# A change to a kernel

A Trainium2 kernel in raw Bass. Each change is traced through the code before it is run; then its result is given, and at the end why.

## The inputs

From the reference program:

~~~python
kernel_name = 'mk_audio_tower_d1_tok_aud1d1024_r4_da87fd'
~~~

The reference program's inputs, by name, type and shape:

~~~text
x: float32 [32, 1024]
L0_tok_W_h: float32 [512, 32]
L0_tok_b_h: float32 [512]
L0_tok_W_o: float32 [256, 512]
L0_tok_b_o: float32 [256]
L0_tok_W_r: float32 [256, 32]
L0_tok_b_r: float32 [256]
L0_attn_Wq: float32 [16, 16]
L0_attn_Wk: float32 [16, 16]
L0_attn_Wv: float32 [16, 16]
L0_attn_W_out: float32 [256, 256]
L0_attn_b_out: float32 [256]
L0_ffn_w_freq_real: float32 [256, 256]
L0_ffn_w_freq_imag: float32 [256, 256]
L0_ffn_bias: float32 [256]
~~~

## The kernel

This version passes the check below. Parts that the changes do not touch are left out, as marked.

~~~python
from contextlib import ExitStack
import concourse.bass as bass
import numpy as np
from concourse import mybir
F32 = mybir.dt.float32
BF16 = mybir.dt.bfloat16
ALU = mybir.AluOpType
ACT = mybir.ActivationFunctionType
AX_X = mybir.AxisListType.X
P = 128
BATCH, LENGTH = 32, 1024
PATCH = 16
TOK = LENGTH // PATCH
TERMS = 6
BIAS = TERMS * PATCH
HID = 512
NC = HID // P
D = 256
HEADS, HD = 16, 16
T = BATCH * TOK // P
GROUP = 4
HALF = D // P
QUADS = 4
EPS = 1e-5
# ... lines 25 to 27 left out
    cosine = np.cos(2 * np.pi * k * n / D)
    sine = np.sin(2 * np.pi * k * n / D)
    sine[0] = np.cos(np.pi * n[0])
# ... lines 31 to 40 left out
FOLDED = np.concatenate([np.arange(P), [P], np.arange(D - 1, P, -1)])
def audio_tower_kernel(nc, a, out):
    with ExitStack() as ctx:
        def sb(name, shape, dtype=F32):
            return ctx.enter_context(nc.sbuf_tensor(name, shape, dtype))
        def sem(name):
            return ctx.enter_context(nc.semaphore(name))
        ident = sb("ident", [P, P])
        ident16 = sb("ident16", [P, P], BF16)
        blocks = sb("blocks", [P, P])
        parity = sb("parity_sb", [P, 4])
        cosine = sb("cosine_sb", [P, D])
        sine = sb("sine_sb", [P, D])
        bh = sb("bh", [P, NC])
        br = sb("br", [P, HALF])
        bo = sb("bo", [P, HALF])
        wf_raw = sb("wf_raw", [P, NC + HALF, 2 * PATCH])
        wb = sb("wb", [P, NC + HALF, PATCH + 1])
        wb_part = [sb(f"wb_part{i}", [P, NC + HALF, PATCH + 1], BF16) for i in range(3)]
        wb_rest = [sb(f"wb_rest{i}", [P, NC + HALF, PATCH + 1]) for i in range(2)]
        w_terms = sb("w_terms", [P, NC + HALF, P], BF16)
        w_termsT = sb("w_termsT", [P, (NC + HALF) * P], BF16)
        wr_termsT = sb("wr_termsT", [P, D], BF16)
        wo_raw = sb("wo_raw", [P, HALF, HID])
        wout_raw = sb("wout_raw", [P, HALF, D])
        woT = sb("woT", [P, NC, D])
        woutT = sb("woutT", [P, HALF, D])
        wqk = sb("wqk", [HD, 3, HD])
        wrep = sb("wrep", [HD, 3, P])
        erep = sb("erep", [HD, P])
        score_w = sb("score_w", [P, P])
        wv_blocks = sb("wv_blocks", [P, P])
# ... lines 73 to 76 left out
        cols = sb("cols", [P, 4, P])
        halfway = sb("halfway", [P, 2, D])
        mix_w = sb("mix_w", [P, HALF, D])
        bout_bc = sb("bout_bc", [P, D])
        fbias_bc = sb("fbias_bc", [P, D])
        xs = sb("xs", [P, T, PATCH])
        x_part = [sb(f"x_part{i}", [P, T, PATCH], BF16) for i in range(3)]
        x_rest = [sb(f"x_rest{i}", [P, T, PATCH]) for i in range(2)]
        x_terms = sb("x_terms", [P, T, P], BF16)
        x_termsT = sb("x_termsT", [P, T * P], BF16)
        hidT = sb("hidT", [P, 2, HID])
        h_all = sb("h_all", [P, T, D])
        hb_all = sb("hb_all", [P, T, D])
        stats1 = sb("stats1", [P, T, 6])
        mv1 = sb("mv1", [P, T, 2])
        ve1 = sb("ve1", [P, T])
        rstd1 = sb("rstd1", [P, T])
        shift1 = sb("shift1", [P, T])
        half_neg = sb("half_neg", [P, T])
        xh = [sb(f"xh{i}", [P, D]) for i in range(2)]
        xblk = [sb(f"xblk{i}", [P, 2, D]) for i in range(2)]
        xT = sb("xT", [P, D])
        xzT = sb("xzT", [P, 2 * HALF, 2, TOK])
        qT = sb("qT", [P, HALF, P])
        rowmax = sb("rowmax", [P, QUADS, 4])
        probs = sb("probs", [P, QUADS, D])
# ... lines 103 to 117 left out
        bank = [ctx.enter_context(nc.psum_tensor(f"bank{i}", [P, 512], F32)) for i in range(8)]
        bank16 = [b[:].bitcast(BF16) for b in bank]
        HID_BANK, MIX_BANK = (0, 1), (5, 6)
        T1_BANK, SIDE_BANK, PROJ_BANK, PV_BANK = 4, 5, 6, 7
        x_loaded, w_loaded, wo_loaded = sem("x_loaded"), sem("w_loaded"), sem("wo_loaded")
        ident_loaded, att_loaded, wout_loaded, freq_loaded, bias_loaded = (
            sem("ident_loaded"), sem("att_loaded"), sem("wout_loaded"), sem("freq_loaded"), sem("bias_loaded"))
        const_set, wb_set, wb_split, x_split = sem("const_set"), sem("wb_set"), sem("wb_split"), sem("x_split")
        w_placed, x_placed = sem("w_placed"), sem("x_placed")
        w_turned, w_copied, x_turned, x_copied = sem("w_turned"), sem("w_copied"), sem("x_turned"), sem("x_copied")
        wo_turned, wo_copied = sem("wo_turned"), sem("wo_copied")
        reps_set, small_done, small_copied = sem("reps_set"), sem("small_done"), sem("small_copied")
        wout_turned, wout_copied, value_done, value_copied = (
            sem("wout_turned"), sem("wout_copied"), sem("value_done"), sem("value_copied"))
        rows_set, cols_set = sem("rows_set"), sem("cols_set")
        halfway_done, halfway_copied, mixw_done, mixw_copied = (
            sem("halfway_done"), sem("halfway_copied"), sem("mixw_done"), sem("mixw_copied"))
        hid_done, silu_done, mix_done = sem("hid_done"), sem("silu_done"), sem("mix_done")
        h_copied, hb_done, stats1_done, mv1_done, ve1_done, rstd1_done, shift1_done = (
# ... lines 137 to 150 left out
        x_tok = a["x"].rearrange("b (n f) -> (b n) f", f=PATCH).rearrange("(t p) f -> p t f", p=P)
        out_tok = out.rearrange("b n d -> (b n) d").rearrange("(t p) d -> p t d", p=P)
        def tile_of(tensor, t):
            return tensor[:, bass.ds(t, 1), :].rearrange("p o n -> p (o n)")
        def first(t, n):
            return isinstance(t, int) and t < n
        def at(i, n):
            return isinstance(i, int) and i == n
        def has(t):
            return not isinstance(t, int) or 0 <= t < T
        X_PARTS = ((0, 0, 3), (1, 3, 2), (2, 5, 1))
        W_PARTS = (0, 1, 2, 0, 1, 0)
        block = ctx.enter_context(nc.Block())
        @block.sync
        def _(sp):
            for g in range(2):
                tiles = slice(g * T // 2, (g + 1) * T // 2)
                sp.dma_start(xs[:, tiles, :], x_tok[:, tiles, :]).then_inc(x_loaded, 16)
            sp.dma_start(wo_raw[:], a["W_o"].rearrange("(c p) i -> p c i", p=P)).then_inc(wo_loaded, 16)
            for i, name in enumerate(("Wq", "Wk", "Wv")):
                sp.dma_start(wqk[:, i, :], a[name]).then_inc(att_loaded, 16)
            sp.dma_start(blocks[:], a["head_blocks"]).then_inc(att_loaded, 16)
            sp.dma_start(parity[:], a["parity"]).then_inc(att_loaded, 16)
            for name, dst in (("wr", fr), ("wi", fi)):
                sp.dma_start(dst[:], a[name].rearrange("(c p) n -> p c n", p=P)).then_inc(freq_loaded, 16)
            def store(t, par):
                sp.wait_ge(y_set, t + 1)
                sp.dma_start(tile_of(out_tok, t), y[par][:]).then_inc(y_stored[par], 16)
            with sp.Fori(0, T // 2) as u:
                store(2 * u, 0)
                store(2 * u + 1, 1)
            for par in range(2):
                sp.wait_ge(y_stored[par], 16 * (T // 2))
        @block.scalar
        def _(act):
            act.dma_start(wf_raw[:, 0:NC, :], a["W_h"].rearrange("(p c) f -> p c f", p=P)).then_inc(w_loaded, 16)
            act.dma_start(wf_raw[:, NC:, :], a["W_r"].rearrange("(p c) f -> p c f", p=P)).then_inc(w_loaded, 16)
            act.dma_start(bh[:], a["b_h"].rearrange("(p c) -> p c", p=P)).then_inc(w_loaded, 16)
            act.dma_start(br[:], a["b_r"].rearrange("(p c) -> p c", p=P)).then_inc(w_loaded, 16)
            act.dma_start(bo[:], a["b_o"].rearrange("(p c) -> p c", p=P)).then_inc(w_loaded, 16)
            act.dma_start(ident[:], a["identity"]).then_inc(ident_loaded, 16)
            act.dma_start(bout_bc[:], a["b_out"].partition_broadcast(P)).then_inc(bias_loaded, 16)
            act.dma_start(cosine[:], a["cosine"]).then_inc(freq_loaded, 16)
            act.dma_start(sine[:], a["sine"]).then_inc(freq_loaded, 16)
            act.dma_start(wout_raw[:], a["W_out"].rearrange("(c p) i -> p c i", p=P)).then_inc(wout_loaded, 16)
            act.dma_start(fbias_bc[:], a["bias"].partition_broadcast(P)).then_inc(bias_loaded, 16)
            act.wait_ge(const_set, 3)
            for part, slot, n in X_PARTS:
                act.wait_ge(x_split, 1 + 2 * part)
                nc.scalar.activation(
                    x_terms[:, :, slot * PATCH:(slot + n) * PATCH].rearrange("p t (n f) -> p t n f", n=n),
                    x_part[part][:].unsqueeze(2).to_broadcast([P, T, n, PATCH]), ACT.Copy).then_inc(x_placed, 1)
            for c in range(NC):
                act.wait_ge(wo_turned, c + 1)
                nc.scalar.activation(woT[:, c, :], bank[2 + c][:, 0:D], ACT.Copy).then_inc(wo_copied, 1)
            for c in range(HALF):
                act.wait_ge(wout_turned, c + 1)
                nc.scalar.activation(woutT[:, c, :], bank[2 + c][:, 0:D], ACT.Copy).then_inc(wout_copied, 1)
            for g in range(2):
                act.wait_ge(x_turned, g + 1)
                nc.scalar.activation(x_termsT[:, g * 1024:(g + 1) * 1024], bank16[6 + g], ACT.Copy).then_inc(x_copied, 1)
            def silu(t, par):
                act.wait_ge(hid_done, t + 1)
                if not first(t, 2):
                    act.wait_ge(mix_done, t - 1)
                nc.scalar.activation(hidT[:, par, :], bank[HID_BANK[par]][:], ACT.Silu).then_inc(silu_done, 1)
            def copy_h(t, par):
                act.wait_ge(mix_done, t + 1)
                nc.scalar.activation(tile_of(h_all, t), bank[MIX_BANK[par]][:, 0:D], ACT.Copy).then_inc(h_copied, 1)
            silu(0, 0)
            silu(1, 1)
            for c in range(HALF):
                act.wait_ge(value_done, c + 1)
                nc.scalar.activation(value_w[:, c, :], bank[2 + c][:, D:2 * D], ACT.Copy).then_inc(value_copied, 1)
            copy_h(0, 0)
            silu(2, 0)
            copy_h(1, 1)
            with act.Fori(1, T // 2 - 1) as u:
                silu(2 * u + 1, 1)
                copy_h(2 * u, 0)
                silu(2 * u + 2, 0)
                copy_h(2 * u + 1, 1)
            def normalize(t, par):
                act.wait_ge(shift1_done, (t // (T // 2) + 1) if isinstance(t, int) else 2)
                if not first(t, 2):
                    act.wait_ge(xblk_same, t - 1)
                    act.wait_ge(xblk_crossed, t - 1)
                nc.scalar.activation(xh[par][:], tile_of(h_all, t), ACT.Identity,
                                     bias=shift1[:, bass.ds(t, 1)], scale=rstd1[:, bass.ds(t, 1)]).then_inc(xh_set, 1)
            def spread_inverse(t):
                act.wait_ge(inv_done, t + 1)
                for half in range(HALF):
                    last = nc.scalar.activation(
                        inv_rows[:, half, :, :].rearrange("p (q e) d -> p q e d", e=2),
                        inv_sum[:, :, half, :].unsqueeze(3).to_broadcast([P, QUADS, 2, HD]), ACT.Copy)
                last.then_inc(inv_spread, 1)
            def exponent(t, j):
                act.wait_ge(shifted, QUADS * t + j + 1)
                nc.scalar.activation(probs[:, j, :], probs[:, j, :], ACT.Exp).then_inc(exp_done, 1)
            def copy_side(lo, hi, n):
                act.wait_ge(side_turned, n)
                nc.scalar.activation(sideT[:, lo:hi], bank[SIDE_BANK][:, lo:hi], ACT.Copy).then_inc(side_copied, 1)
            def copy_x(t):
                act.wait_ge(x1_turned, t + 1)
                nc.scalar.activation(xT[:], bank[T1_BANK][:, 0:D], ACT.Copy).then_inc(xT_copied, 1)
                for e in range(2):
                    nc.scalar.activation(xzT[:, :, e, :], bank[T1_BANK][:, 0:D].rearrange("p (g k) -> p g k", k=TOK),
                                         ACT.Copy, scale=parity[:, e:e + 1]).then_inc(xzT_copied, 1)
            def copy_q(t):
                act.wait_ge(q_done, t + 1)
                nc.scalar.activation(qT[:].rearrange("p a t -> p (a t)"), bank[PV_BANK][:, 0:D],
                                     ACT.Copy).then_inc(q_copied, 1)
            def copy_p(t, part):
                act.wait_ge(p_turned, 2 * t + part + 1)
                nc.scalar.activation(pT[:, 4 * part:4 * part + 4, :].rearrange("p a t -> p (a t)"),
                                     bank[(SIDE_BANK, T1_BANK)[part]][:], ACT.Copy).then_inc(p_copied, 1)
            def copy_halfway():
                act.wait_ge(halfway_done, 2)
                nc.scalar.activation(halfway[:].rearrange("p c n -> p (c n)"), bank[PROJ_BANK][:],
                                     ACT.Copy).then_inc(halfway_copied, 1)
            def copy_mix_weights():
                act.wait_ge(mixw_done, HALF)
                nc.scalar.activation(mix_w[:].rearrange("p c n -> p (c n)"), bank[SIDE_BANK][:],
                                     ACT.Copy, scale=1.0 / D).then_inc(mixw_copied, 1)
            def step(i, par):
                if has(i):
                    spread_inverse(i)
                if has(i + 2):
                    normalize(i + 2, par)
                if has(i) or has(i - 1):
                    copy_side(0 if has(i - 1) else D, 2 * D if has(i) else D, i + 1)
                if has(i + 1):
                    exponent(i + 1, 0)
                    exponent(i + 1, 1)
                if has(i + 2):
                    copy_x(i + 2)
                if has(i + 1):
                    exponent(i + 1, 2)
                    exponent(i + 1, 3)
                if at(i, -1):
                    copy_halfway()
                if at(i, 0):
                    copy_mix_weights()
                if has(i + 2):
                    copy_q(i + 2)
                if has(i + 1):
                    copy_p(i + 1, 0)
                    copy_p(i + 1, 1)
# ... lines 299 to 308 left out
                step(2 * u, 0)
                step(2 * u + 1, 1)
            for i in range(T - 2, T + 1):
                step(i, i % 2)
        @block.gpsimd
        def _(pool):
            nc.gpsimd.memset(w_terms[:], 0.0).then_inc(const_set, 1)
            nc.gpsimd.memset(x_terms[:, :, BIAS + 3:P], 0.0).then_inc(const_set, 1)
            nc.gpsimd.memset(x_terms[:, :, BIAS:BIAS + 3], 1.0).then_inc(const_set, 1)
            nc.gpsimd.memset(half_neg[:], -0.5).then_inc(const_set, 1)
            for i in range(2):
                nc.gpsimd.memset(xblk[i][:], 0.0).then_inc(const_set, 1)
            pool.wait_ge(const_set, 6)
            pool.wait_ge(bias_loaded, 32)
            def residual_bias(g):
                tiles = slice(GROUP * g, GROUP * (g + 1))
                pool.wait_ge(h_copied, GROUP * (g + 1))
                nc.gpsimd.tensor_tensor(hb_all[:, tiles, :], h_all[:, tiles, :],
                                        bout_bc[:].unsqueeze(1).to_broadcast([P, GROUP, D]),
                                        ALU.add).then_inc(hb_done, 1)
            def inv_std1(half):
                tiles = slice(T // 2 * half, T // 2 * (half + 1))
                pool.wait_ge(ve1_done, half + 1)
                nc.gpsimd.tensor_tensor(rstd1[:, tiles], ve1[:, tiles], half_neg[:, tiles],
                                        ALU.pow).then_inc(rstd1_done, 1)
# ... lines 334 to 336 left out
            residual_bias(2)
            def halve_sums(t, part):
                quads = slice(2 * part, 2 * part + 2)
                pr = probs[:, quads, :].rearrange("p q (h s k) -> p (q h) s k", s=2, k=TOK // 2)
                nc.gpsimd.tensor_tensor(half_sums[:, quads, :, :].rearrange("p q h k -> p (q h) k"),
                                        pr[:, :, 0, :], pr[:, :, 1, :], ALU.add).then_inc(half_sums_done, 1)
            def place_same(par):
                for b in range(2):
                    last = nc.gpsimd.tensor_scalar(
                        xblk[par][:, b, :].rearrange("p (g e d) -> p g e d", e=2, d=HD)[:, :, b, :],
                        xh[par][:].rearrange("p (g e d) -> p g e d", e=2, d=HD)[:, :, b, :],
                        parity[:, 2 + b:3 + b], 1.0, ALU.mult, ALU.mult)
                last.then_inc(xblk_same, 1)
            def inv_std2(t):
                pool.wait_ge(ve2_done, t + 1)
                if not first(t, 1):
                    pool.wait_ge(xh2_set, t)
                nc.gpsimd.tensor_tensor(rstd2[:], ve2[:], half_neg[:, 0:1], ALU.pow).then_inc(rstd2_done, 1)
            def add_bias(t, par):
                if not first(t, 2):
                    pool.wait_ge(y_set, t - 1)
                nc.gpsimd.tensor_tensor(h2b[par][:], h2[:], fbias_bc[:], ALU.add).then_inc(h2b_done, 1)
            def step(i, par):
                if has(i + 1):
                    pool.wait_ge(exp_done, QUADS * (i + 1) + 2)
                    if not first(i + 1, 1):
                        pool.wait_ge(sums_done, i + 1)
                    halve_sums(i + 1, 0)
                    if has(i + 2):
                        pool.wait_ge(xh_set, i + 3)
                        if has(i):
                            pool.wait_ge(pv_done, i + 1)
                    pool.wait_ge(exp_done, QUADS * (i + 1) + 4)
                    halve_sums(i + 1, 1)
                if has(i + 2):
                    place_same(par)
                if has(i):
                    inv_std2(i)
                    add_bias(i, par)
            pool.wait_ge(xh_set, 1)
            place_same(0)
            step(-1, 1)
# ... lines 379 to 388 left out
        def _(dve):
            dve.wait_ge(w_loaded, 80)
            nc.vector.tensor_copy(wb[:, :, 0:PATCH], wf_raw[:, :, 0:PATCH]).then_inc(wb_set, 1)
            nc.vector.tensor_reduce(wb[:, :, PATCH], wf_raw[:, :, PATCH:], AX_X, ALU.add).then_inc(wb_set, 1)
            nc.vector.tensor_tensor(br[:], br[:], bo[:], ALU.add).then_inc(wb_set, 1)
            dve.wait_ge(wb_set, 3)
            nc.vector.tensor_tensor(wb[:, 0:NC, PATCH], wb[:, 0:NC, PATCH], bh[:], ALU.add).then_inc(wb_set, 1)
            nc.vector.tensor_tensor(wb[:, NC:, PATCH], wb[:, NC:, PATCH], br[:], ALU.add).then_inc(wb_set, 1)
            def split(src, part, rest, done):
                nc.vector.tensor_copy(part[0][:], src[:]).then_inc(done, 1)
                dve.wait_ge(done, 1)
                nc.vector.tensor_tensor(rest[0][:], src[:], part[0][:], ALU.subtract).then_inc(done, 1)
                dve.wait_ge(done, 2)
                nc.vector.tensor_copy(part[1][:], rest[0][:]).then_inc(done, 1)
                dve.wait_ge(done, 3)
                nc.vector.tensor_tensor(rest[1][:], rest[0][:], part[1][:], ALU.subtract).then_inc(done, 1)
                dve.wait_ge(done, 4)
                nc.vector.tensor_copy(part[2][:], rest[1][:]).then_inc(done, 1)
            dve.wait_ge(wb_set, 5)
            split(wb, wb_part, wb_rest, wb_split)
            dve.wait_ge(x_loaded, 32)
            split(xs, x_part, x_rest, x_split)
            dve.wait_ge(wb_split, 5)
            dve.wait_ge(const_set, 1)
            for slot, part in enumerate(W_PARTS):
                nc.vector.tensor_copy(w_terms[:, :, slot * PATCH:(slot + 1) * PATCH], wb_part[part][:, :, 0:PATCH])
            for part in range(3):
                last = nc.vector.tensor_copy(w_terms[:, :, BIAS + part], wb_part[part][:, :, PATCH])
            last.then_inc(w_placed, 1)
            dve.wait_ge(ident_loaded, 16)
            nc.vector.tensor_copy(ident16[:], ident[:]).then_inc(w_placed, 1)
            dve.wait_ge(att_loaded, 80)
            nc.vector.tensor_copy(wrep[:].rearrange("p i (r d) -> p i r d", d=HD),
                                  wqk[:].unsqueeze(2).to_broadcast([HD, 3, P // HD, HD])).then_inc(reps_set, 1)
            nc.vector.tensor_copy(erep[:].rearrange("p (r d) -> p r d", d=HD),
                                  ident[0:HD, 0:HD].unsqueeze(1).to_broadcast([HD, P // HD, HD])).then_inc(reps_set, 1)
            dve.wait_ge(w_turned, 1)
            nc.vector.tensor_copy(w_termsT[:, 0:HID], bank16[0][:, 0:HID]).then_inc(w_copied, 1)
            dve.wait_ge(w_turned, 2)
            nc.vector.tensor_copy(wr_termsT[:].rearrange("f (p c) -> f c p", c=HALF),
                                  bank16[1][:, 0:D].rearrange("f (c p) -> f c p", c=HALF)).then_inc(w_copied, 1)
            dve.wait_ge(small_done, 1)
            nc.vector.scalar_tensor_tensor(score_w[:], bank[0][:, 0:P], float(D) ** -0.5, blocks[:],
                                           ALU.mult, ALU.mult).then_inc(small_copied, 1)
            dve.wait_ge(small_done, 2)
            nc.vector.tensor_tensor(wv_blocks[:], bank[1][:, 0:P], blocks[:], ALU.mult).then_inc(small_copied, 1)
            dve.wait_ge(freq_loaded, 64)
            nc.vector.tensor_tensor(rows[:, 0, :], fr[:, 0, :], fr[:, 1, :], ALU.add).then_inc(rows_set, 1)
            nc.vector.tensor_tensor(rows[:, 1, :], fi[:, 0, :], fi[:, 1, :], ALU.subtract).then_inc(rows_set, 1)
            nc.vector.tensor_tensor(rows[:, 2, :], fi[:, 0, :], fi[:, 1, :], ALU.add).then_inc(rows_set, 1)
            nc.vector.tensor_tensor(rows[:, 3, :], fr[:, 1, :], fr[:, 0, :], ALU.subtract).then_inc(rows_set, 1)
            dve.wait_ge(rows_set, 4)
            nc.vector.tensor_copy(rows[0:1, 0, :], fr[0:1, 0, :]).then_inc(rows_set, 1)
# ... lines 442 to 452 left out
            def statistics(half):
                with dve.Fori(T // 2 * half, T // 2 * (half + 1)) as t:
                    dve.wait_ge(h_copied, t + 1)
                    nc.vector.bn_stats(tile_of(stats1, t), tile_of(h_all, t)).then_inc(stats1_done, 1)
            def variance1(half):
                tiles = slice(T // 2 * half, T // 2 * (half + 1))
                dve.wait_ge(stats1_done, T // 2 * (half + 1))
                for t in range(T // 2 * half, T // 2 * (half + 1)):
                    nc.vector.bn_aggr(mv1[:, t, :], stats1[:, t, :]).then_inc(mv1_done, 1)
                dve.wait_ge(mv1_done, T // 2 * (half + 1))
                nc.vector.tensor_scalar(ve1[:, tiles], mv1[:, tiles, 1], EPS, None, ALU.add).then_inc(ve1_done, 1)
            def mean_shift(half):
                tiles = slice(T // 2 * half, T // 2 * (half + 1))
                dve.wait_ge(rstd1_done, half + 1)
                nc.vector.scalar_tensor_tensor(shift1[:, tiles], mv1[:, tiles, 0], -1.0, rstd1[:, tiles],
                                               ALU.mult, ALU.mult).then_inc(shift1_done, 1)
            statistics(0)
            variance1(0)
            mean_shift(0)
            statistics(1)
            def place_crossed(t, par):
                dve.wait_ge(xh_set, t + 1)
                for b in range(2):
                    e = 1 - b
                    last = nc.vector.tensor_copy(
                        xblk[par][TOK * e:TOK * e + TOK, b, :].rearrange("p (g e d) -> p g e d", e=2, d=HD)[:, :, e, :],
                        xh[par][TOK * b:TOK * b + TOK, :].rearrange("p (g e d) -> p g e d", e=2, d=HD)[:, :, e, :])
                last.then_inc(xblk_crossed, 1)
            def maximum(t, j):
                dve.wait_ge(scores_done, QUADS * t + j + 1)
                nc.vector.tensor_reduce(rowmax[:, j, :], bank[j][:, 0:D].rearrange("p (h k) -> p h k", k=TOK),
                                        AX_X, ALU.max).then_inc(max_done, 1)
            def shift(t, j):
                dve.wait_ge(max_done, QUADS * t + j + 1)
                nc.vector.tensor_tensor(probs[:, j, :].rearrange("p (h k) -> p h k", k=TOK),
                                        bank[j][:, 0:D].rearrange("p (h k) -> p h k", k=TOK),
                                        rowmax[:, j, :].unsqueeze(2).to_broadcast([P, 4, TOK]),
                                        ALU.subtract).then_inc(shifted, 1)
            def divide(t):
                dve.wait_ge(side_copied, t + 1)
                dve.wait_ge(pv_done, t + 1)
                nc.vector.tensor_tensor(onT[:].rearrange("p a t -> p (a t)"), bank[PV_BANK][:, 0:D],
                                        sideT[:, D:2 * D], ALU.mult).then_inc(on_set, 1)
            def finish(t, par):
                dve.wait_ge(h2b_done, t + 1)
                if not first(t, 2):
                    dve.wait_ge(y_stored[par], 16 * (t // 2) if isinstance(t, int) else (t - par) * 8)
                dve.wait_ge(freq_done, t + 1)
                nc.vector.tensor_tensor(y[par][:], bank[SIDE_BANK][:, 0:D], h2b[par][:], ALU.add).then_inc(y_set, 1)
            def residual(t):
                if not first(t, 1):
                    dve.wait_ge(h2b_done, t)
                dve.wait_ge(proj_done, t + 1)
                nc.vector.tensor_tensor(h2[:], bank[PROJ_BANK][:, 0:D], tile_of(hb_all, t), ALU.add).then_inc(h2_done, 1)
                dve.wait_ge(h2_done, t + 1)
                nc.vector.bn_stats(stats2[:], h2[:]).then_inc(stats2_done, 1)
                dve.wait_ge(stats2_done, t + 1)
            def variance(t):
                nc.vector.bn_aggr(mv2[:], stats2[:]).then_inc(mv2_done, 1)
                dve.wait_ge(mv2_done, t + 1)
                nc.vector.tensor_scalar(ve2[:], mv2[:, 1:2], EPS, None, ALU.add).then_inc(ve2_done, 1)
            def inverse_sums(t):
                dve.wait_ge(half_sums_done, 2 * t + 2)
                nc.vector.tensor_reduce(sums[:].rearrange("p q a e -> p (q a e)"),
                                        half_sums[:].rearrange("p q h k -> p (q h) k"), AX_X,
                                        ALU.add).then_inc(sums_done, 1)
                dve.wait_ge(sums_done, t + 1)
                nc.vector.reciprocal(inv_sum[:], sums[:]).then_inc(inv_done, 1)
            def norm2(t):
                dve.wait_ge(rstd2_done, t + 1)
                nc.vector.tensor_scalar(xh2[:], h2[:], mv2[:, 0:1], rstd2[:, 0:1],
                                        ALU.subtract, ALU.mult).then_inc(xh2_set, 1)
            def step(i, par):
                if has(i - 1):
                    finish(i - 1, 1 - par)
                if has(i):
                    residual(i)
                if has(i + 2):
                    place_crossed(i + 2, par)
                if has(i):
                    variance(i)
                if has(i + 1):
                    inverse_sums(i + 1)
                if has(i):
                    norm2(i)
                if has(i + 2):
                    maximum(i + 2, 0)
                if has(i + 2):
                    maximum(i + 2, 1)
                    shift(i + 2, 0)
                    maximum(i + 2, 2)
                    shift(i + 2, 1)
                    maximum(i + 2, 3)
                if has(i + 1):
                    divide(i + 1)
                if has(i + 2):
                    shift(i + 2, 2)
                    shift(i + 2, 3)
            dve.wait_ge(const_set, 6)
            step(-2, 0)
            variance1(1)
            step(-1, 1)
            mean_shift(1)
            dve.wait_ge(hb_done, T // GROUP)
            for i in range(0, 2):
                step(i, i % 2)
            with dve.Fori(1, T // 2 - 1) as u:
                step(2 * u, 0)
                step(2 * u + 1, 1)
            for i in range(T - 2, T + 1):
                step(i, i % 2)
        @block.tensor
        def _(pe):
            pe.wait_ge(w_placed, 2)
            for c in range(NC):
                last = pe.transpose(bank16[0][:, c * P:(c + 1) * P], w_terms[:, c, :], ident16[:])
            last.then_inc(w_turned, 1)
            for c in range(HALF):
                last = pe.transpose(bank16[1][:, c * P:(c + 1) * P], w_terms[:, NC + c, :], ident16[:])
            last.then_inc(w_turned, 1)
            pe.wait_ge(wo_loaded, 16)
            for c in range(NC):
                for k in range(HALF):
                    last = pe.transpose(bank[2 + c][:, k * P:(k + 1) * P], wo_raw[:, k, bass.ds(c, P, step=NC)],
                                        ident[:])
                last.then_inc(wo_turned, 1)
            pe.wait_ge(x_placed, 3)
            for t in range(T):
                last = pe.transpose(bank16[6 + t // 8][:, t % 8 * P:(t % 8 + 1) * P], x_terms[:, t, :], ident16[:])
                if t % 8 == 7:
                    last.then_inc(x_turned, 1)
            pe.wait_ge(reps_set, 2)
            pe.wait_ge(w_copied, 2)
            pe.matmul(bank[0][:, 0:P], wrep[:, 0, :], wrep[:, 1, :], start=True, stop=True).then_inc(small_done, 1)
            pe.matmul(bank[1][:, 0:P], erep[:], wrep[:, 2, :], start=True, stop=True).then_inc(small_done, 1)
            pe.wait_ge(wout_loaded, 16)
            pe.wait_ge(wo_copied, NC)
            for c in range(HALF):
                for k in range(HALF):
                    last = pe.transpose(bank[2 + c][:, k * P:(k + 1) * P], wout_raw[:, k, c * P:(c + 1) * P], ident[:])
                last.then_inc(wout_turned, 1)
            pe.wait_ge(small_copied, 2)
            pe.wait_ge(x_copied, 2)
            def hidden(t, par):
                if not first(t, 2):
                    pe.wait_ge(silu_done, t - 1)
                for c in range(NC):
                    last = pe.matmul(bank[HID_BANK[par]][:, c * P:(c + 1) * P], w_termsT[:, c * P:(c + 1) * P],
                                     x_termsT[:, bass.ds(t * P, P)], start=True, stop=True)
                last.then_inc(hid_done, 1)
            def mix(t, par):
                pe.wait_ge(silu_done, t + 1)
                if not first(t, 2):
                    pe.wait_ge(h_copied, t - 1)
                for c in range(NC):
                    pe.matmul(bank[MIX_BANK[par]][:, 0:D], hidT[:, par, c * P:(c + 1) * P], woT[:, c, :],
                              start=(c == 0), stop=False)
                pe.matmul(bank[MIX_BANK[par]][:, 0:D], x_termsT[:, bass.ds(t * P, P)], wr_termsT[:],
                          start=False, stop=True).then_inc(mix_done, 1)
            hidden(0, 0)
            hidden(1, 1)
            pe.wait_ge(wout_copied, HALF)
            for c in range(HALF):
                pe.matmul(bank[2 + c][:, D:2 * D], wv_blocks[:], woutT[:, c, :], start=True, stop=True).then_inc(value_done, 1)
            mix(0, 0)
            hidden(2, 0)
            mix(1, 1)
            with pe.Fori(1, T // 2 - 1) as u:
                hidden(2 * u + 1, 1)
                mix(2 * u, 0)
                hidden(2 * u + 2, 0)
                mix(2 * u + 1, 1)
            def scores(t):
                for j in range(QUADS):
# ... lines 627 to 662 left out
            def mix_freq(t):
                pe.wait_ge(side_copied, t + 2)
                for half in range(HALF):
                    last = pe.matmul(bank[SIDE_BANK][:, 0:D], sideT[:, half * P:(half + 1) * P], mix_w[:, half, :],
                                     start=(half == 0), stop=(half == HALF - 1))
                last.then_inc(freq_done, 1)
# ... lines 669 to 676 left out
            def turn_x(t, par):
# ... lines 678 to 683 left out
                last.then_inc(x1_turned, 1)
            def turn_p(t, part):
                pe.wait_ge(exp_done, QUADS * t + 2 * part + 2)
                if part == 0 and at(t, 1):
                    pe.wait_ge(mixw_copied, 1)
# ... lines 689 to 705 left out
            def rows_spectrum():
                pe.wait_ge(cols_set, 4)
                for c in range(2):
                    pe.matmul(bank[PROJ_BANK][:, c * D:(c + 1) * D], cols[:, 2 * c, :], cosine[:], start=True, stop=False)
                    pe.matmul(bank[PROJ_BANK][:, c * D:(c + 1) * D], cols[:, 2 * c + 1, :], sine[:], start=False,
                              stop=True).then_inc(halfway_done, 1)
            def cols_spectrum():
                pe.wait_ge(halfway_copied, 1)
                pe.wait_ge(side_copied, 1)
                for c in range(HALF):
                    pe.matmul(bank[SIDE_BANK][:, c * D:(c + 1) * D], halfway[:, 0, c * P:(c + 1) * P], cosine[:],
                              start=True, stop=False)
                    pe.matmul(bank[SIDE_BANK][:, c * D:(c + 1) * D], halfway[:, 1, c * P:(c + 1) * P], sine[:],
                              start=False, stop=True).then_inc(mixw_done, 1)
            def step(i, par):
                if has(i + 1):
                    pe.wait_ge(xzT_copied, 2 * (i + 2))
                    pe.wait_ge(q_copied, i + 2)
                    scores(i + 1)
                if has(i) or has(i - 1):
                    side(i)
                if has(i):
                    weigh(i, par)
                if has(i + 2):
                    turn_x(i + 2, par)
                if at(i, -1):
                    rows_spectrum()
                if at(i, 0):
                    cols_spectrum()
                if has(i - 1):
                    mix_freq(i - 1)
                if has(i):
                    project(i)
                if has(i + 2):
                    query(i + 2)
                if has(i + 1):
                    turn_p(i + 1, 0)
                    turn_p(i + 1, 1)
# ... lines 744 to 758 left out
_INS = {
# ... lines 760 to 764 left out
def kernel(**inputs):
# ... lines 766 to 773 left out
    for short, v in data.items():
        v = np.ascontiguousarray(v)
        arrays[f"in_{short}"] = v
        args[short] = nc.dram_tensor(f"in_{short}", v.shape, mybir.dt.from_np(v.dtype), kind="ExternalInput").ap()
    out = nc.dram_tensor("out_0", (BATCH, TOK, D), F32, kind="ExternalOutput").ap()
# ... lines 779 to 782 left out
~~~

## The check

Each version is built for the chip and then run in the instruction-level simulator with its race detector on. The run must end, and the outputs must be finite and agree with the reference within bounds. A version can fail by a data race, a semaphore race, a deadlock, NaN or inf, wrong values, a read of memory that it has not written, or a refusal by the build. The simulator fills memory that was never written with NaN and refuses most reads of bytes that still belong to an earlier tile.

## Change 1, to the kernel above

~~~diff
--- before.py
+++ after.py
@@ -12,7 +12,8 @@
 PATCH = 16
 TOK = LENGTH // PATCH
 TERMS = 6
-BIAS = TERMS * PATCH
+TERM = PATCH + 1
+STACK = TERMS * TERM
 HID = 512
 NC = HID // P
 D = 256
@@ -55,9 +56,8 @@
         br = sb("br", [P, HALF])
         bo = sb("bo", [P, HALF])
         wf_raw = sb("wf_raw", [P, NC + HALF, 2 * PATCH])
-        wb = sb("wb", [P, NC + HALF, PATCH + 1])
-        wb_part = [sb(f"wb_part{i}", [P, NC + HALF, PATCH + 1], BF16) for i in range(3)]
-        wb_rest = [sb(f"wb_rest{i}", [P, NC + HALF, PATCH + 1]) for i in range(2)]
+        wb = sb("wb", [P, NC + HALF, TERM])
+        wb_rest = [sb(f"wb_rest{i}", [P, NC + HALF, TERM]) for i in range(2)]
         w_terms = sb("w_terms", [P, NC + HALF, P], BF16)
         w_termsT = sb("w_termsT", [P, (NC + HALF) * P], BF16)
         wr_termsT = sb("wr_termsT", [P, D], BF16)
@@ -80,7 +80,6 @@
         bout_bc = sb("bout_bc", [P, D])
         fbias_bc = sb("fbias_bc", [P, D])
         xs = sb("xs", [P, T, PATCH])
-        x_part = [sb(f"x_part{i}", [P, T, PATCH], BF16) for i in range(3)]
         x_rest = [sb(f"x_rest{i}", [P, T, PATCH]) for i in range(2)]
         x_terms = sb("x_terms", [P, T, P], BF16)
         x_termsT = sb("x_termsT", [P, T * P], BF16)
@@ -93,6 +92,7 @@
         rstd1 = sb("rstd1", [P, T])
         shift1 = sb("shift1", [P, T])
         half_neg = sb("half_neg", [P, T])
+        warm = sb("warm", [P, 1])
         xh = [sb(f"xh{i}", [P, D]) for i in range(2)]
         xblk = [sb(f"xblk{i}", [P, 2, D]) for i in range(2)]
         xT = sb("xT", [P, D])
@@ -122,8 +122,10 @@
         x_loaded, w_loaded, wo_loaded = sem("x_loaded"), sem("w_loaded"), sem("wo_loaded")
         ident_loaded, att_loaded, wout_loaded, freq_loaded, bias_loaded = (
             sem("ident_loaded"), sem("att_loaded"), sem("wout_loaded"), sem("freq_loaded"), sem("bias_loaded"))
-        const_set, wb_set, wb_split, x_split = sem("const_set"), sem("wb_set"), sem("wb_split"), sem("x_split")
-        w_placed, x_placed = sem("w_placed"), sem("x_placed")
+        const_set, wb_set, ident16_set = sem("const_set"), sem("wb_set"), sem("ident16_set")
+        w_placed, w_rest_set, x_placed, x_rest_set = (
+            sem("w_placed"), sem("w_rest_set"), sem("x_placed"), sem("x_rest_set"))
+        x_late_copied = sem("x_late_copied")
         w_turned, w_copied, x_turned, x_copied = sem("w_turned"), sem("w_copied"), sem("x_turned"), sem("x_copied")
         wo_turned, wo_copied = sem("wo_turned"), sem("wo_copied")
         reps_set, small_done, small_copied = sem("reps_set"), sem("small_done"), sem("small_copied")
@@ -158,21 +160,27 @@
             return isinstance(i, int) and i == n
         def has(t):
             return not isinstance(t, int) or 0 <= t < T
-        X_PARTS = ((0, 0, 3), (1, 3, 2), (2, 5, 1))
-        W_PARTS = (0, 1, 2, 0, 1, 0)
+        X_SLOTS = (slice(0, 3), slice(3, 5), slice(5, 6))
+        W_SLOTS = (slice(1, 6, 2), slice(2, 5, 2), slice(0, 1))
+        x_slots = x_terms[:, :, 0:STACK].rearrange("p t (n f) -> p t n f", f=TERM)
+        w_slots = w_terms[:, :, 0:STACK].rearrange("p c (n f) -> p c n f", f=TERM)
         block = ctx.enter_context(nc.Block())
         @block.sync
         def _(sp):
-            for g in range(2):
-                tiles = slice(g * T // 2, (g + 1) * T // 2)
-                sp.dma_start(xs[:, tiles, :], x_tok[:, tiles, :]).then_inc(x_loaded, 16)
+            sp.dma_start(xs[:], x_tok).then_inc(x_loaded, 16)
+            sp.dma_start(ident[:], a["identity"]).then_inc(ident_loaded, 16)
             sp.dma_start(wo_raw[:], a["W_o"].rearrange("(c p) i -> p c i", p=P)).then_inc(wo_loaded, 16)
             for i, name in enumerate(("Wq", "Wk", "Wv")):
                 sp.dma_start(wqk[:, i, :], a[name]).then_inc(att_loaded, 16)
             sp.dma_start(blocks[:], a["head_blocks"]).then_inc(att_loaded, 16)
             sp.dma_start(parity[:], a["parity"]).then_inc(att_loaded, 16)
+            sp.dma_start(wout_raw[:], a["W_out"].rearrange("(c p) i -> p c i", p=P)).then_inc(wout_loaded, 16)
+            sp.dma_start(bout_bc[:], a["b_out"].partition_broadcast(P)).then_inc(bias_loaded, 16)
             for name, dst in (("wr", fr), ("wi", fi)):
                 sp.dma_start(dst[:], a[name].rearrange("(c p) n -> p c n", p=P)).then_inc(freq_loaded, 16)
+            sp.dma_start(cosine[:], a["cosine"]).then_inc(freq_loaded, 16)
+            sp.dma_start(sine[:], a["sine"]).then_inc(freq_loaded, 16)
+            sp.dma_start(fbias_bc[:], a["bias"].partition_broadcast(P)).then_inc(bias_loaded, 16)
             def store(t, par):
                 sp.wait_ge(y_set, t + 1)
                 sp.dma_start(tile_of(out_tok, t), y[par][:]).then_inc(y_stored[par], 16)
@@ -188,27 +196,22 @@
             act.dma_start(bh[:], a["b_h"].rearrange("(p c) -> p c", p=P)).then_inc(w_loaded, 16)
             act.dma_start(br[:], a["b_r"].rearrange("(p c) -> p c", p=P)).then_inc(w_loaded, 16)
             act.dma_start(bo[:], a["b_o"].rearrange("(p c) -> p c", p=P)).then_inc(w_loaded, 16)
-            act.dma_start(ident[:], a["identity"]).then_inc(ident_loaded, 16)
-            act.dma_start(bout_bc[:], a["b_out"].partition_broadcast(P)).then_inc(bias_loaded, 16)
-            act.dma_start(cosine[:], a["cosine"]).then_inc(freq_loaded, 16)
-            act.dma_start(sine[:], a["sine"]).then_inc(freq_loaded, 16)
-            act.dma_start(wout_raw[:], a["W_out"].rearrange("(c p) i -> p c i", p=P)).then_inc(wout_loaded, 16)
-            act.dma_start(fbias_bc[:], a["bias"].partition_broadcast(P)).then_inc(bias_loaded, 16)
-            act.wait_ge(const_set, 3)
-            for part, slot, n in X_PARTS:
-                act.wait_ge(x_split, 1 + 2 * part)
-                nc.scalar.activation(
-                    x_terms[:, :, slot * PATCH:(slot + n) * PATCH].rearrange("p t (n f) -> p t n f", n=n),
-                    x_part[part][:].unsqueeze(2).to_broadcast([P, T, n, PATCH]), ACT.Copy).then_inc(x_placed, 1)
-            for c in range(NC):
+            act.wait_ge(const_set, 1)
+            nc.scalar.activation(warm[:], half_neg[:, 0:1], ACT.Silu)
+            act.wait_ge(x_loaded, 16)
+            for part, src in enumerate((xs, *x_rest)):
+                n = X_SLOTS[part].stop - X_SLOTS[part].start
+                if part > 0:
+                    act.wait_ge(x_rest_set, part)
+                nc.scalar.activation(x_slots[:, :, X_SLOTS[part], 0:PATCH],
+                                     src[:].unsqueeze(2).to_broadcast([P, T, n, PATCH]), ACT.Copy).then_inc(x_placed, 1)
+            for g in range(2):
+                act.wait_ge(x_turned, g + 1)
+                nc.scalar.activation(x_termsT[:, g * HID:(g + 1) * HID], bank16[6 + g][:, 0:HID],
+                                     ACT.Copy).then_inc(x_copied, 1)
+            for c in range(2, NC):
                 act.wait_ge(wo_turned, c + 1)
                 nc.scalar.activation(woT[:, c, :], bank[2 + c][:, 0:D], ACT.Copy).then_inc(wo_copied, 1)
-            for c in range(HALF):
-                act.wait_ge(wout_turned, c + 1)
-                nc.scalar.activation(woutT[:, c, :], bank[2 + c][:, 0:D], ACT.Copy).then_inc(wout_copied, 1)
-            for g in range(2):
-                act.wait_ge(x_turned, g + 1)
-                nc.scalar.activation(x_termsT[:, g * 1024:(g + 1) * 1024], bank16[6 + g], ACT.Copy).then_inc(x_copied, 1)
             def silu(t, par):
                 act.wait_ge(hid_done, t + 1)
                 if not first(t, 2):
@@ -219,10 +222,10 @@
                 nc.scalar.activation(tile_of(h_all, t), bank[MIX_BANK[par]][:, 0:D], ACT.Copy).then_inc(h_copied, 1)
             silu(0, 0)
             silu(1, 1)
+            copy_h(0, 0)
             for c in range(HALF):
                 act.wait_ge(value_done, c + 1)
                 nc.scalar.activation(value_w[:, c, :], bank[2 + c][:, D:2 * D], ACT.Copy).then_inc(value_copied, 1)
-            copy_h(0, 0)
             silu(2, 0)
             copy_h(1, 1)
             with act.Fori(1, T // 2 - 1) as u:
@@ -312,13 +315,16 @@
                 step(i, i % 2)
         @block.gpsimd
         def _(pool):
-            nc.gpsimd.memset(w_terms[:], 0.0).then_inc(const_set, 1)
-            nc.gpsimd.memset(x_terms[:, :, BIAS + 3:P], 0.0).then_inc(const_set, 1)
-            nc.gpsimd.memset(x_terms[:, :, BIAS:BIAS + 3], 1.0).then_inc(const_set, 1)
             nc.gpsimd.memset(half_neg[:], -0.5).then_inc(const_set, 1)
+            nc.gpsimd.memset(w_terms[:, :, STACK:P], 0.0).then_inc(const_set, 1)
+            nc.gpsimd.memset(x_terms[:, :, STACK:P], 0.0).then_inc(const_set, 1)
+            nc.gpsimd.memset(x_slots[:, :, 0:3, PATCH], 1.0).then_inc(const_set, 1)
+            nc.gpsimd.memset(x_slots[:, :, 3:TERMS, PATCH], 0.0).then_inc(const_set, 1)
             for i in range(2):
                 nc.gpsimd.memset(xblk[i][:], 0.0).then_inc(const_set, 1)
-            pool.wait_ge(const_set, 6)
+            pool.wait_ge(ident_loaded, 16)
+            nc.gpsimd.tensor_copy(ident16[:], ident[:]).then_inc(ident16_set, 1)
+            pool.wait_ge(const_set, 7)
             pool.wait_ge(bias_loaded, 32)
             def residual_bias(g):
                 tiles = slice(GROUP * g, GROUP * (g + 1))
@@ -394,29 +400,29 @@
             dve.wait_ge(wb_set, 3)
             nc.vector.tensor_tensor(wb[:, 0:NC, PATCH], wb[:, 0:NC, PATCH], bh[:], ALU.add).then_inc(wb_set, 1)
             nc.vector.tensor_tensor(wb[:, NC:, PATCH], wb[:, NC:, PATCH], br[:], ALU.add).then_inc(wb_set, 1)
-            def split(src, part, rest, done):
-                nc.vector.tensor_copy(part[0][:], src[:]).then_inc(done, 1)
-                dve.wait_ge(done, 1)
-                nc.vector.tensor_tensor(rest[0][:], src[:], part[0][:], ALU.subtract).then_inc(done, 1)
-                dve.wait_ge(done, 2)
-                nc.vector.tensor_copy(part[1][:], rest[0][:]).then_inc(done, 1)
-                dve.wait_ge(done, 3)
-                nc.vector.tensor_tensor(rest[1][:], rest[0][:], part[1][:], ALU.subtract).then_inc(done, 1)
-                dve.wait_ge(done, 4)
-                nc.vector.tensor_copy(part[2][:], rest[1][:]).then_inc(done, 1)
+            def place_w(part, src):
+                n = len(range(*W_SLOTS[part].indices(TERMS)))
+                nc.vector.tensor_copy(w_slots[:, :, W_SLOTS[part], :],
+                                      src[:].unsqueeze(2).to_broadcast([P, NC + HALF, n, TERM])).then_inc(w_placed, 1)
+            def w_remainder(part, src):
+                dve.wait_ge(w_placed, part + 1)
+                nc.vector.tensor_tensor(wb_rest[part][:], src[:], w_slots[:, :, W_SLOTS[part].start, :],
+                                        ALU.subtract).then_inc(w_rest_set, 1)
+            def x_remainder(part, src):
+                dve.wait_ge(x_placed, part + 1)
+                nc.vector.tensor_tensor(x_rest[part][:], src[:], x_slots[:, :, X_SLOTS[part].start, 0:PATCH],
+                                        ALU.subtract).then_inc(x_rest_set, 1)
             dve.wait_ge(wb_set, 5)
-            split(wb, wb_part, wb_rest, wb_split)
-            dve.wait_ge(x_loaded, 32)
-            split(xs, x_part, x_rest, x_split)
-            dve.wait_ge(wb_split, 5)
-            dve.wait_ge(const_set, 1)
-            for slot, part in enumerate(W_PARTS):
-                nc.vector.tensor_copy(w_terms[:, :, slot * PATCH:(slot + 1) * PATCH], wb_part[part][:, :, 0:PATCH])
-            for part in range(3):
-                last = nc.vector.tensor_copy(w_terms[:, :, BIAS + part], wb_part[part][:, :, PATCH])
-            last.then_inc(w_placed, 1)
-            dve.wait_ge(ident_loaded, 16)
-            nc.vector.tensor_copy(ident16[:], ident[:]).then_inc(w_placed, 1)
+            place_w(0, wb)
+            w_remainder(0, wb)
+            x_remainder(0, xs)
+            dve.wait_ge(w_rest_set, 1)
+            place_w(1, wb_rest[0])
+            w_remainder(1, wb_rest[0])
+            dve.wait_ge(x_rest_set, 1)
+            x_remainder(1, x_rest[0])
+            dve.wait_ge(w_rest_set, 2)
+            place_w(2, wb_rest[1])
             dve.wait_ge(att_loaded, 80)
             nc.vector.tensor_copy(wrep[:].rearrange("p i (r d) -> p i r d", d=HD),
                                   wqk[:].unsqueeze(2).to_broadcast([HD, 3, P // HD, HD])).then_inc(reps_set, 1)
@@ -427,11 +433,19 @@
             dve.wait_ge(w_turned, 2)
             nc.vector.tensor_copy(wr_termsT[:].rearrange("f (p c) -> f c p", c=HALF),
                                   bank16[1][:, 0:D].rearrange("f (c p) -> f c p", c=HALF)).then_inc(w_copied, 1)
+            for c in range(2):
+                dve.wait_ge(wo_turned, c + 1)
+                nc.vector.tensor_copy(woT[:, c, :], bank[2 + c][:, 0:D]).then_inc(wo_copied, 1)
+            dve.wait_ge(x_turned, 3)
+            nc.vector.tensor_copy(x_termsT[:, 2 * HID:], bank16[7]).then_inc(x_late_copied, 1)
             dve.wait_ge(small_done, 1)
-            nc.vector.scalar_tensor_tensor(score_w[:], bank[0][:, 0:P], float(D) ** -0.5, blocks[:],
+            nc.vector.scalar_tensor_tensor(score_w[:], bank[4][:, 0:P], float(D) ** -0.5, blocks[:],
                                            ALU.mult, ALU.mult).then_inc(small_copied, 1)
             dve.wait_ge(small_done, 2)
-            nc.vector.tensor_tensor(wv_blocks[:], bank[1][:, 0:P], blocks[:], ALU.mult).then_inc(small_copied, 1)
+            nc.vector.tensor_tensor(wv_blocks[:], bank[4][:, P:2 * P], blocks[:], ALU.mult).then_inc(small_copied, 1)
+            for c in range(HALF):
+                dve.wait_ge(wout_turned, c + 1)
+                nc.vector.tensor_copy(woutT[:, c, :], bank[2 + c][:, 0:D]).then_inc(wout_copied, 1)
             dve.wait_ge(freq_loaded, 64)
             nc.vector.tensor_tensor(rows[:, 0, :], fr[:, 0, :], fr[:, 1, :], ALU.add).then_inc(rows_set, 1)
             nc.vector.tensor_tensor(rows[:, 1, :], fi[:, 0, :], fi[:, 1, :], ALU.subtract).then_inc(rows_set, 1)
@@ -548,7 +562,7 @@
                 if has(i + 2):
                     shift(i + 2, 2)
                     shift(i + 2, 3)
-            dve.wait_ge(const_set, 6)
+            dve.wait_ge(const_set, 7)
             step(-2, 0)
             variance1(1)
             step(-1, 1)
@@ -563,10 +577,20 @@
                 step(i, i % 2)
         @block.tensor
         def _(pe):
-            pe.wait_ge(w_placed, 2)
+            def turn_stacks(t0, n, to):
+                for t in range(t0, t0 + n):
+                    last = pe.transpose(bank16[to][:, (t - t0) * P:(t - t0 + 1) * P], x_terms[:, t, :], ident16[:])
+                last.then_inc(x_turned, 1)
+            pe.wait_ge(ident_loaded, 16)
+            pe.wait_ge(const_set, 5)
+            pe.wait_ge(ident16_set, 1)
+            pe.wait_ge(w_placed, 3)
             for c in range(NC):
                 last = pe.transpose(bank16[0][:, c * P:(c + 1) * P], w_terms[:, c, :], ident16[:])
             last.then_inc(w_turned, 1)
+            pe.wait_ge(x_placed, 3)
+            turn_stacks(0, 4, 6)
+            turn_stacks(4, 4, 7)
             for c in range(HALF):
                 last = pe.transpose(bank16[1][:, c * P:(c + 1) * P], w_terms[:, NC + c, :], ident16[:])
             last.then_inc(w_turned, 1)
@@ -576,23 +600,6 @@
                     last = pe.transpose(bank[2 + c][:, k * P:(k + 1) * P], wo_raw[:, k, bass.ds(c, P, step=NC)],
                                         ident[:])
                 last.then_inc(wo_turned, 1)
-            pe.wait_ge(x_placed, 3)
-            for t in range(T):
-                last = pe.transpose(bank16[6 + t // 8][:, t % 8 * P:(t % 8 + 1) * P], x_terms[:, t, :], ident16[:])
-                if t % 8 == 7:
-                    last.then_inc(x_turned, 1)
-            pe.wait_ge(reps_set, 2)
-            pe.wait_ge(w_copied, 2)
-            pe.matmul(bank[0][:, 0:P], wrep[:, 0, :], wrep[:, 1, :], start=True, stop=True).then_inc(small_done, 1)
-            pe.matmul(bank[1][:, 0:P], erep[:], wrep[:, 2, :], start=True, stop=True).then_inc(small_done, 1)
-            pe.wait_ge(wout_loaded, 16)
-            pe.wait_ge(wo_copied, NC)
-            for c in range(HALF):
-                for k in range(HALF):
-                    last = pe.transpose(bank[2 + c][:, k * P:(k + 1) * P], wout_raw[:, k, c * P:(c + 1) * P], ident[:])
-                last.then_inc(wout_turned, 1)
-            pe.wait_ge(small_copied, 2)
-            pe.wait_ge(x_copied, 2)
             def hidden(t, par):
                 if not first(t, 2):
                     pe.wait_ge(silu_done, t - 1)
@@ -609,14 +616,30 @@
                               start=(c == 0), stop=False)
                 pe.matmul(bank[MIX_BANK[par]][:, 0:D], x_termsT[:, bass.ds(t * P, P)], wr_termsT[:],
                           start=False, stop=True).then_inc(mix_done, 1)
+            pe.wait_ge(w_copied, 1)
+            pe.wait_ge(x_copied, 1)
             hidden(0, 0)
+            pe.wait_ge(w_copied, 2)
             hidden(1, 1)
+            pe.wait_ge(x_copied, 2)
+            turn_stacks(8, 8, 7)
+            pe.wait_ge(wo_copied, NC)
+            pe.wait_ge(reps_set, 2)
+            pe.matmul(bank[4][:, 0:P], wrep[:, 0, :], wrep[:, 1, :], start=True, stop=True).then_inc(small_done, 1)
+            pe.matmul(bank[4][:, P:2 * P], erep[:], wrep[:, 2, :], start=True, stop=True).then_inc(small_done, 1)
+            pe.wait_ge(wout_loaded, 16)
+            for c in range(HALF):
+                for k in range(HALF):
+                    last = pe.transpose(bank[2 + c][:, k * P:(k + 1) * P], wout_raw[:, k, c * P:(c + 1) * P], ident[:])
+                last.then_inc(wout_turned, 1)
+            mix(0, 0)
+            pe.wait_ge(small_copied, 2)
             pe.wait_ge(wout_copied, HALF)
             for c in range(HALF):
                 pe.matmul(bank[2 + c][:, D:2 * D], wv_blocks[:], woutT[:, c, :], start=True, stop=True).then_inc(value_done, 1)
-            mix(0, 0)
             hidden(2, 0)
             mix(1, 1)
+            pe.wait_ge(x_late_copied, 1)
             with pe.Fori(1, T // 2 - 1) as u:
                 hidden(2 * u + 1, 1)
                 mix(2 * u, 0)
~~~

### Trace

1. Hunks in order.
 - Constants: `BIAS` goes; `TERM = 17` and `STACK = 102` come in.
 - Buffers: `wb_part` and `x_part` go, `warm` [P, 1] comes in.
 - Semaphores: `wb_split` and `x_split` go; `ident16_set`, `w_rest_set`, `x_rest_set` and `x_late_copied` come in.
 - Slot views: `X_SLOTS`, `W_SLOTS`, `x_slots`, `w_slots`.
 - sync: `xs` becomes one DMA; `ident`, `wout_raw`, `bout_bc`, `cosine`, `sine` and `fbias_bc` move here.
 - scalar: `warm` activation, copies into `x_slots`, `x_termsT` 0:1024, `woT` only for c=2,3, `copy_h(0, 0)` ahead of the value copies.
 - gpsimd: seven memsets, then the `ident16` copy.
 - vector: `place_w` and the remainders, `woT` c=0,1, late `x_termsT`, the small results read from bank 4, `woutT`. The wait on `ident_loaded` goes.
 - tensor: new order, banks 6 and 7 for the stacks, both small matmuls in bank 4.

2. Slot arithmetic. x part 0 fills slots 0,1,2, part 1 fills 3,4, part 2 fills 5. w part 0 fills 1,3,5, part 1 fills 2,4, part 2 fills 0. The products per slot are x0w2, x0w0, x0w1, x1w0, x1w1, x2w0, the same six as `W_PARTS` gave. The bias column is 1 in slots 0..2, against w2, w0, w1, and 0 in slots 3..5. The tail 102:128 is zeroed in both stacks. The values agree.

3. Splitting chain. `place_w(0, wb)` raises `w_placed` to 1; `w_remainder(0)` waits for 1, reads slot 1 and sets `w_rest_set` 1. `place_w(1)` follows a wait for 1, `w_remainder(1)` waits `w_placed` 2 and reads slot 2, and `place_w(2)` follows `w_rest_set` 2. For x, scalar part 0 gives `x_placed` 1, the vector remainder gives `x_rest_set` 1, scalar part 1 waits for it, and so on. `x_remainder(1, ...)` waits `x_placed` 2 and reads slot 3. No cycle, and each bf16 part is read after its write.

4. Does the vector engine read `xs` before it is loaded? It now has no `x_loaded` wait, but `x_remainder(0, xs)` waits `x_placed` 1, which the scalar engine raises after `act.wait_ge(x_loaded, 16)`. Ordered through that chain.

5. Memsets. `act.wait_ge(const_set, 1)` covers `half_neg`, now the first memset. The scalar copies write columns 0:16 of each slot and the Pool memsets write column 16 and the tail, so the bytes are disjoint. PE waits `const_set` 5, which are the first five memsets. The later waits on 7 match 5 + 2. `warm` has one writer and no reader.

6. DMA totals: `x_loaded` 16, `ident_loaded` 16, `att_loaded` 5 × 16 = 80, `bias_loaded` 32, `freq_loaded` 4 × 16 = 64, `wout_loaded` 16, `w_loaded` 80. All match their waits.

7. Removed waits on the vector engine, those inside `split` aside: `x_loaded` 32, `wb_split` 5, `const_set` 1, `ident_loaded` 16. The last one stood before `nc.vector.tensor_copy(ident16[:], ident[:])`, and that copy is now on gpsimd. Does the vector engine still read `ident`? It does: `nc.vector.tensor_copy(erep[:]..., ident[0:HD, 0:HD].unsqueeze(1)...)` is unchanged. The waits ahead of it in the new code are `w_loaded` 80, `wb_set`, `w_placed`, `x_placed`, `w_rest_set`, `x_rest_set` and `att_loaded` 80.

8. Can any of those carry the identity load? `x_placed` comes from the scalar engine, which waits `const_set` 1, `x_loaded` and `x_rest_set`; the Pool raises `const_set` before its own `pool.wait_ge(ident_loaded, 16)`. `att_loaded` comes from five DMAs issued on sync after the `ident` DMA. The Trainium skill, in "DMA: Bandwidth & Descriptors", says completion is not FIFO per issuing engine and that only the first DMA's own semaphore shows that its data landed. `wqk` slices of 16 partitions and the 128-partition `ident` also spread differently over the engines. `dve.wait_ge(w_turned, 1)`, which would carry it through PE, comes after the `erep` copy. So the DMA write of `ident` and the vector read of `ident[0:16, 0:16]` are unordered. This is a data race.

9. Bank use on PE. Bank 0: the w transposes, read by vector, then `hidden(0, 0)` after `w_copied` 1. Bank 1: `hidden(1, 1)` after `w_copied` 2. Bank 6: stacks 0..3, copied by scalar; `mix(1, 1)` comes after `x_copied` 2. Bank 7: stacks 4..7, then 8..15 after `x_copied` 2; `x_termsT[:, 1024:]` takes all 1024 bf16 columns. Banks 2..5: wo, released by `pe.wait_ge(wo_copied, NC)`, two increments from vector and two from scalar, waited at the sum. These close.

10. Bank 4. PE issues `pe.matmul(bank[4][:, 0:P], ...)` with `small_done` 1 and at once `pe.matmul(bank[4][:, P:2 * P], ...)` with `small_done` 2, with no wait between them. The vector engine does `dve.wait_ge(small_done, 1)` and then reads `bank[4][:, 0:P]` for `score_w`. Could the read meet the second write? Columns 0:128 and 128:256 differ, but a 512-column fp32 bank is one 2 KiB bank and both cover all partitions. The skill's "PSUM — Partial Sum Buffer" states that a TensorE write and a VectorE access on one bank and quadrant at once collide, disjoint columns included. Before the change these were banks 0 and 1. Nothing orders the `score_w` read against the second matmul: a second unordered pair. The bits are not at fault, since both matmuls are single groups with `start=True`.

11. Value matmuls write `bank[2 + c][:, D:2 * D]` after `wout_copied` 2 and `small_copied` 2, so the vector reads of banks 2, 3 are finished. For c=1 the scalar engine reads bank 2 while PE writes bank 3: different banks.

12. Progress. PE: w transposes, `x_placed` 3, stacks, `w_turned` 2, wo transposes, `hidden(0)`, `hidden(1)`, stacks 8..15, then `wo_copied` 4 and `reps_set` 2, both reachable. Vector waits `x_turned` 3 before the small reads, and PE, once past the wo transposes, reaches that needing only scalar's `x_copied` 2 and vector's `w_copied` 2. `mix(0, 0)` needs `silu_done` 1; `copy_h(0, 0)` needs `mix_done` 1, issued before the value matmuls. `hidden(2, 0)` needs `silu_done` 1. In the loop, stack 8 is first used after `x_late_copied` 1. No cycle appears. The bodies of scores, side, turn_x, turn_p and others are partly unseen and carry no weight here.

13. Weighing. Slots, counts and progress hold. Two unordered pairs remain. The `erep` copy reads `ident` with no wait that carries `ident_loaded`; it is met first and is unordered on every schedule. The bank 4 read beside the second small matmul is the second. In a timed run the identity may well land early and the values come out right, so the race detector is the expected reporter. The forecast is a data race.

Verdict before the run: it fails with a data race (chance of passing: 6 in 100).

### Result

The version failed with a data race.

~~~text
PsumBankConflict: PSUM bank conflict (core 0): DVE READ(bank4) and the earlier PE WRITE(bank4) both use PSUM bank 4, partitions 0-31, and nothing orders them: the earlier instruction is PE instruction #40 and engine DVE is only synchronized with PE instructions through #39.
Prior Instruction I-1044 :  PE Matmult out=[dt.float32@bank4_set+128:[[512, 128], [1, 128]]] in=[dt.float32@wrep_set+256:[[384, 16], [1, 128]], dt.float32@erep_set:[[128, 16], [1, 128]]] start_tensor_calc=True stop_tensor_calc=True tile_size=(32, 128) tile_position=(0, 0)  update:S[small_done]++1
Current Instruction I-584 : DVE TensorScalarPtr wait:S[small_done]>=1 out=[dt.float32@score_w_set:[[128, 128], [1, 128]]] in=[dt.float32@bank4_set:[[512, 128], [1, 128]], 0.0625, dt.float32@blocks_set:[[128, 128], [1, 128]]] op0=AluOpType.mult reverse0=False op1=AluOpType.mult reverse1=False apply_transpose=False is_tensor_scalar_addr=False is_scalar_tensor_tensor=True is_tensor_tensor_scan=False negate_second_output=False  update:S[small_copied]++1
~~~

## Trying a fix

Step 10 found this fault: I-1044 is the second small matmul, PE #40, and I-584 the `score_w` read of bank 4, whose `small_done` wait of 1 covers PE only through #39. A wait of 2 covers both. Step 8's missing `ident_loaded` wait is mended too.

~~~diff
--- before.py
+++ after.py
@@ -424,4 +424,5 @@
             dve.wait_ge(w_rest_set, 2)
             place_w(2, wb_rest[1])
+            dve.wait_ge(ident_loaded, 16)
             dve.wait_ge(att_loaded, 80)
             nc.vector.tensor_copy(wrep[:].rearrange("p i (r d) -> p i r d", d=HD),
@@ -439,5 +440,5 @@
             dve.wait_ge(x_turned, 3)
             nc.vector.tensor_copy(x_termsT[:, 2 * HID:], bank16[7]).then_inc(x_late_copied, 1)
-            dve.wait_ge(small_done, 1)
+            dve.wait_ge(small_done, 2)
             nc.vector.scalar_tensor_tensor(score_w[:], bank[4][:, 0:P], float(D) ** -0.5, blocks[:],
                                            ALU.mult, ALU.mult).then_inc(small_copied, 1)
~~~

Waiting for 2 puts both bank 4 matmuls before either vector read; PE issues them back to back, so no cycle arises. The new `ident_loaded` wait matches its single DMA, which depends on nothing. PE's next printed write to bank 4 is likely behind `small_copied` 2. The remaining risk is a hidden fault in the reordered prologue or in left-out lines; the printed counts close, so a pass is likely. Chance of passing: 88 in 100.

The patched version passed the check.

The run confirms that `small_done` 2 cures the bank conflict; no chip run was made. The `score_w` read no longer overlaps the second matmul, and the old wait for 2 below it is now redundant. The added `ident_loaded` wait was not tested alone, so calling it a mend is not proven: no run reported step 8's pair. No later PE write to bank 4 is printed, but the try's "likely behind `small_copied` 2" needs no left-out line: the PE code up to `pe.wait_ge(small_copied, 2)` is printed and writes bank 4 no more after the two small matmuls, and any later PE write comes behind that wait.

## Why change 1 failed

The deciding rule is on the Trainium skill's PSUM page: a TensorE write and a VectorE access must not meet in one bank and quadrant, even at disjoint columns. In the passing kernel the two products went to `bank[0]` and `bank[1]`, so the early read touched another bank. On a chip an overlap raises `PSUM_COLLISION` and can return wrong read data; whether the two overlap here was not measured.

The trace in hindsight. The forecast was right, decided by step 10. Step 13 ranks the identity read as "met first" and "unordered on every schedule". The `erep` copy precedes the `score_w` read on the vector queue, yet the failing run names bank 4, so the check likely did not object to step 8's pair. The patched version adds a wait there and so does not settle it.

For a chip, step 8 overstates its case. By the rule of the DMA page, a 16-partition and a 128-partition transfer both use 16 engines, so they need not "spread differently over the engines". `att_loaded` 80 also needs the 128-partition `blocks` load, issued after `ident` on the same queue, and each engine's increment lands only after every earlier write from that engine. The page's warning concerns a later DMA on fewer engines, so a race on `ident` is not shown, though the added wait states the order plainly. Step 13's "Two unordered pairs remain" is therefore supported for one pair only.

To carry over. When results that had separate PSUM banks are packed into one, check that any two accesses by different engines to one bank and quadrant are ordered by a wait, one way or the other, whichever columns they use. A wait for the matmul that produced a read's columns does not cover the matmuls that PE issues after it into that bank.
